# A change to a kernel

A Trainium2 kernel in Tile. Each change is traced through the code before it is run; then its result is given, and at the end why.

## The inputs

The reference program's inputs, by name, type and shape:

~~~text
x: float32 [8, 64, 512]
ctx_1024: float32 [8, 1601, 512]
mask_1x1xSxS2_ik0: int32 [1, 1, 64, 1601]
L0_xattn_Wq: float32 [512, 512]
L0_xattn_bq: float32 [512]
L0_xattn_Wk: float32 [512, 512]
L0_xattn_bk: float32 [512]
L0_xattn_Wv: float32 [512, 512]
L0_xattn_bv: float32 [512]
L0_xattn_Wo: float32 [512, 512]
L0_xattn_bo: float32 [512]
L0_attn_norm_w: float32 [512]
L0_attn_norm_b: float32 [512]
L0_attn_fast_in_w: float32 [2048, 512]
L0_attn_fast_conv_w: float32 [1024, 4]
L0_attn_fast_conv_b: float32 [1024]
L0_attn_fast_x_w: float32 [96, 1024]
L0_attn_fast_dtp_w: float32 [1024, 64]
L0_attn_fast_dtp_b: float32 [1024]
L0_attn_fast_A_log: float32 [1024, 16]
L0_attn_fast_D: float32 [1024]
L0_attn_fast_mout_w: float32 [512, 1024]
L0_attn_slow_in_w: float32 [2048, 512]
L0_attn_slow_conv_w: float32 [1024, 4]
L0_attn_slow_conv_b: float32 [1024]
L0_attn_slow_x_w: float32 [96, 1024]
L0_attn_slow_dtp_w: float32 [1024, 64]
L0_attn_slow_dtp_b: float32 [1024]
L0_attn_slow_A_log: float32 [1024, 16]
L0_attn_slow_D: float32 [1024]
L0_attn_slow_mout_w: float32 [512, 1024]
L0_attn_track_weights: float32 [2]
L0_attn_proj_w: float32 [512, 512]
L0_attn_proj_b: float32 [512]
L0_ffn_Wr: float32 [512, 8]
L0_ffn_br: float32 [8]
L0_ffn_W1: float32 [8, 512, 2048]
L0_ffn_b1: float32 [8, 2048]
L0_ffn_g1: float32 [8, 2048]
L0_ffn_be1: float32 [8, 2048]
L0_ffn_W2: float32 [8, 2048, 512]
L0_ffn_b2: float32 [8, 512]
L0_ffn_g2: float32 [8, 512]
L0_ffn_be2: float32 [8, 512]
~~~

## The kernel

This version passes the check below.

~~~python
import math
from contextlib import ExitStack
import concourse.bass as bass
import concourse.tile as tile
from concourse import mybir
from concourse.masks import make_identity
from concourse._compat import with_exitstack
F32 = mybir.dt.float32
I32 = mybir.dt.int32
AF = mybir.ActivationFunctionType
ALU = mybir.AluOpType
AX = mybir.AxisListType
PSUM = bass.MemoryType.PSUM
P = 128
B, S, D = 8, 64, 512
T = B * S
NT = T // P
ND = D // P
SK = 1601
H, HD = 16, 32
KC = (SK + P - 1) // P
SBLK = [(o, min(512, SK - o)) for o in range(0, SK, 512)]
DI, NS, R = 1024, 16, 64
NCH = DI // P
DCONV = 4
E, F = 8, 2048
NF = F // P
EPS = 1e-5
NEG = -1e10
_COLS = {}
_n = 0
for _name, _w in (
    [("bq", ND), ("bk", ND), ("nw", ND), ("nb", ND)]
    + [(f"{k}{t}", w) for t in range(2) for k, w in (("cw", NCH * DCONV), ("cb", NCH), ("dtb", NCH), ("D", NCH), ("Al", NCH * NS))]
    + [("b1", E * NF), ("g1", E * NF), ("be1", E * NF)]
):
    _COLS[_name] = (_n, _w)
    _n += _w
NVEC = _n
@with_exitstack
def perceiver_block(ctx: ExitStack, tc: tile.TileContext, a: dict, out: bass.AP):
    nc = tc.nc
    const = ctx.enter_context(tc.tile_pool(name="const", bufs=1))
    small = ctx.enter_context(tc.tile_pool(name="small", bufs=2))
    xr = const.tile([P, NT, D], F32, name="xr")
    nc.sync.dma_start(xr, a["x"].rearrange("(c p) d -> p c d", p=P))
    vec = const.tile([P, NVEC], F32, name="vec")
    nc.gpsimd.dma_start(vec, a["vec"])
    ident = const.tile([P, P], F32, name="ident")
    make_identity(nc, ident)
    eps = const.tile([P, 1], F32, name="eps")
    nc.gpsimd.memset(eps, EPS)
    one = const.tile([P, 1], F32, name="one")
    nc.gpsimd.memset(one, 1.0)
    mean_f = const.tile([P, P], F32, name="mean_f")
    nc.gpsimd.memset(mean_f, 1.0 / F)
    def col(name, i, n=1):
        o = _COLS[name][0] + i
        return vec[:, o : o + n]
    def rstd_of(var, n):
        std = small.tile([P, n], F32, tag=f"std{n}", name="std")
        nc.scalar.activation(std, var, AF.Sqrt, bias=eps)
        rs = small.tile([P, n], F32, tag=f"rs{n}", name="rs")
        nc.vector.reciprocal(rs, std)
        return rs
    def layernorm(dst, src):
        st = small.tile([P, NT, 6], F32, tag="lnst", name="lnst")
        mv = small.tile([P, NT, 2], F32, tag="lnmv", name="lnmv")
        for c in range(NT):
            nc.vector.bn_stats(st[:, c, :], src[:, c, :])
            nc.vector.bn_aggr(mv[:, c, :], st[:, c, :])
        rs = rstd_of(mv[:, :, 1], NT)
        for c in range(NT):
            nc.vector.tensor_scalar(
                dst[:, c, :], src[:, c, :], mv[:, c, 0:1], rs[:, c : c + 1], ALU.subtract, ALU.mult
            )
    def transposed(pool, dst, src, scale=None, bias=None):
        for m in range(ND):
            tp = pool.tile([P, NT, P], F32, tag="mm", name="tp")
            for c in range(NT):
                nc.tensor.transpose(tp[:, c, :], src[:, c, m * P : (m + 1) * P], ident)
            flat = tp.rearrange("p c x -> p (c x)")
            if scale is None:
                nc.vector.tensor_copy(dst[m], flat)
            else:
                nc.vector.tensor_scalar(dst[m], flat, scale(m), bias(m), ALU.mult, ALU.add)
    with tc.tile_pool(name="at1", bufs=1) as at1, tc.tile_pool(name="at2", bufs=2) as at2, tc.tile_pool(
        name="pa", bufs=2, space=PSUM
    ) as pa:
        wk = at1.tile([P, ND, D], F32, name="wk")
        wv = at1.tile([P, ND, D], F32, name="wv")
        wq = at1.tile([P, ND, D], F32, tag="wqo", name="wq")
        nc.sync.dma_start(wq, a["wq"].rearrange("(k p) e -> p k e", p=P))
        nc.gpsimd.dma_start(wk, a["wk"].rearrange("(k p) e -> p k e", p=P))
        nc.gpsimd.dma_start(wv, a["wv"].rearrange("(k p) e -> p k e", p=P))
        def load_ctx(b):
            tiles = []
            for k in range(ND):
                t = at1.tile([P, SK], F32, tag="ctx", bufs=6, name=f"ctx_{b}_{k}")
                nc.sync.dma_start(t, a["ctx"][b, k * P : (k + 1) * P, :])
                tiles.append(t)
            return tiles
        bv = at1.tile([P, D], F32, name="bv")
        nc.gpsimd.dma_start(bv, a["bv"].partition_broadcast(P))
        bo = at1.tile([P, D], F32, name="bo")
        nc.gpsimd.dma_start(bo, a["bo"].partition_broadcast(P))
        mset = at1.tile([P, SK], F32, name="mset")
        madd = at1.tile([P, SK], F32, name="madd")
        mint = at2.tile([P, SK], I32, tag="sc", name="mint")
        for hh in range(2):
            nc.gpsimd.dma_start(mint[hh * S : (hh + 1) * S, :], a["mask"])
        nc.vector.tensor_scalar(mset, mint, 0.0, None, ALU.not_equal)
        nc.vector.tensor_scalar(madd, mset, -1.0, -NEG, ALU.add, ALU.mult)
        qbd = at1.tile([P, ND, B, 2 * S], F32, name="qbd")
        nc.gpsimd.memset(qbd, 0.0)
        xn = at1.tile([P, NT, D], F32, tag="xn", name="xn")
        def vtile(name):
            return at1.tile([P, D], F32, tag="vt", bufs=KC + 4, name=name)
        xnT = [vtile(f"xnT{k}") for k in range(ND)]
        layernorm(xn, xr)
        transposed(pa, xnT, xn)
        for ec in range(ND):
            qp = pa.tile([P, T], F32, tag="mm", name="qp")
            for k in range(ND):
                nc.tensor.matmul(qp, wq[:, k, ec * P : (ec + 1) * P], xnT[k], start=(k == 0), stop=(k == ND - 1))
            for r in range(4):
                rows = slice(r * HD, (r + 1) * HD)
                hh = r % 2
                nc.vector.tensor_scalar(
                    qbd[rows, ec, :, hh * S : (hh + 1) * S],
                    qp[rows, :].rearrange("p (b s) -> p b s", b=B),
                    col("bq", ec)[rows, :],
                    None,
                    ALU.add,
                )
        def project_k(b, ctx_t, kts):
            for ec in range(ND):
                kt = at1.tile([P, SK], F32, tag="kt", bufs=5, name=f"kt_{b}_{ec}")
                kts.append(kt)
                for o, n in SBLK:
                    kp = pa.tile([P, 512], F32, tag="mm", name="kp")
                    for k in range(ND):
                        nc.tensor.matmul(
                            kp[:, :n],
                            wk[:, k, ec * P : (ec + 1) * P],
                            ctx_t[k][:, o : o + n],
                            start=(k == 0),
                            stop=(k == ND - 1),
                        )
                    nc.scalar.activation(kt[:, o : o + n], kp[:, :n], AF.Identity, bias=col("bk", ec))
                    yield
        def project_v(b, ctx_t, vts):
            for j in range(KC):
                n = min(P, SK - j * P)
                vt = vtile(f"vt_{b}_{j}")
                vts.append(vt)
                vp = pa.tile([P, D], F32, tag="mm", name="vp")
                for k in range(ND):
                    nc.tensor.matmul(
                        vp[:n, :], ctx_t[k][:, j * P : j * P + n], wv[:, k, :], start=(k == 0), stop=(k == ND - 1)
                    )
                nc.scalar.copy(vt[:n, :], vp[:n, :])
                yield
        oat = at1.tile([P, NT, D], F32, tag="xn", name="oat")
        def scores(b, hp, kts):
            ec, r0 = hp // 2, (hp % 2) * 2 * HD
            sc = at2.tile([P, SK], F32, tag="sc", name="sc")
            for o, n in SBLK:
                sp = pa.tile([P, 512], F32, tag="sp", name="sp")
                nc.tensor.matmul(
                    sp[:, :n], qbd[r0 : r0 + 2 * HD, ec, b, :], kts[ec][r0 : r0 + 2 * HD, o : o + n], start=True, stop=True
                )
                nc.vector.scalar_tensor_tensor(
                    sc[:, o : o + n], sp[:, :n], 1.0 / math.sqrt(HD), mset[:, o : o + n], ALU.mult, ALU.mult
                )
            mx = small.tile([P, 1], F32, tag="mx", name="mx")
            nc.vector.tensor_tensor_reduce(sc, sc, madd, 1.0, -3.0e38, ALU.add, ALU.max, mx)
            nmx = small.tile([P, 1], F32, tag="nmx", name="nmx")
            nc.vector.tensor_scalar(nmx, mx, -1.0, None, ALU.mult)
            sm = small.tile([P, 1], F32, tag="sm", name="sm")
            nc.scalar.activation(sc, sc, AF.Exp, bias=nmx, accum_out=sm)
            rsm = small.tile([P, 1], F32, tag="rsm", name="rsm")
            nc.vector.reciprocal(rsm, sm)
            return sc, rsm
        def values(b, hp, vts, sc, rsm):
            at = at2.tile([P, KC, P], F32, tag="at", name="at")
            for g in range(0, KC, 4):
                js = range(g, min(g + 4, KC))
                tp = pa.tile([P, 4, P], F32, tag="tp", name="atp")
                for j in js:
                    n = min(P, SK - j * P)
                    nc.tensor.transpose(tp[:n, j - g, :], sc[:, j * P : j * P + n], ident)
                full = [j for j in js if SK - j * P >= P]
                if full:
                    eng = nc.scalar.copy if g == 4 else nc.vector.tensor_copy
                    eng(at[:, g : g + len(full), :], tp[:, : len(full), :])
                for j in js:
                    if j not in full:
                        n = SK - j * P
                        nc.scalar.copy(at[:n, j, :], tp[:n, j - g, :])
            op = pa.tile([P, 2 * HD], F32, tag="op", name="op")
            for j in range(KC):
                n = min(P, SK - j * P)
                nc.tensor.matmul(
                    op,
                    at[:n, j, :],
                    vts[j][:n, hp * 2 * HD : (hp + 1) * 2 * HD],
                    start=(j == 0),
                    stop=(j == KC - 1),
                )
            for hh in range(2):
                h = 2 * hp + hh
                rows = slice(hh * S, (hh + 1) * S)
                nc.vector.scalar_tensor_tensor(
                    oat[(b % 2) * S : (b % 2 + 1) * S, b // 2, h * HD : (h + 1) * HD],
                    op[rows, hh * HD : (hh + 1) * HD],
                    rsm[rows, :],
                    bv[rows, h * HD : (h + 1) * HD],
                    ALU.mult,
                    ALU.add,
                )
        kts, vts, ctx_t = [], [], load_ctx(0)
        for _ in project_k(0, ctx_t, kts):
            pass
        for _ in project_v(0, ctx_t, vts):
            pass
        for b in range(B):
            last = b == B - 1
            nkts, nvts = [], []
            if not last:
                ctx_t = load_ctx(b + 1)
            kwork = iter(()) if last else project_k(b + 1, ctx_t, nkts)
            vwork = iter(()) if last else project_v(b + 1, ctx_t, nvts)
            pending = None
            for hp in range(H // 2):
                got = scores(b, hp, kts)
                for _ in range(2):
                    next(kwork, None)
                if pending is not None:
                    values(*pending)
                pending = (b, hp, vts, *got)
            for _ in range(4):
                next(vwork, None)
            values(*pending)
            for _ in vwork:
                pass
            kts, vts = nkts, nvts
        wo = at1.tile([P, ND, D], F32, tag="wqo", name="wo")
        nc.sync.dma_start(wo, a["wo"].rearrange("(k p) e -> p k e", p=P))
        oT = [vtile(f"oT{k}") for k in range(ND)]
        transposed(pa, oT, oat)
        for c in range(NT):
            ap_ = pa.tile([P, D], F32, tag="mm", name="ap")
            for k in range(ND):
                nc.tensor.matmul(ap_, oT[k][:, c * P : (c + 1) * P], wo[:, k, :], start=(k == 0), stop=(k == ND - 1))
            nc.vector.tensor_tensor(xr[:, c, :], xr[:, c, :], ap_, ALU.add)
            nc.gpsimd.tensor_tensor(xr[:, c, :], xr[:, c, :], bo, ALU.add)
    with tc.tile_pool(name="mb1", bufs=1) as mb1, tc.tile_pool(name="mb2", bufs=2) as mb2, tc.tile_pool(
        name="pm", bufs=2, space=PSUM
    ) as pm, tc.tile_pool(name="pc", bufs=1, space=PSUM) as pc:
        hn = [mb1.tile([P, T], F32, tag=f"hn{k}", name=f"hn{k}") for k in range(ND)]
        with tc.tile_pool(name="mbl", bufs=1) as mbl:
            l1 = mbl.tile([P, NT, D], F32, name="l1")
            layernorm(l1, xr)
            layernorm(l1, l1)
            transposed(pm, hn, l1, lambda m: col("nw", m), lambda m: col("nb", m))
        tw = mb1.tile([P, 2], F32, name="tw")
        nc.gpsimd.dma_start(tw, a["tw"].partition_broadcast(P))
        twm = small.tile([P, 1], F32, tag="twm", name="twm")
        nc.vector.tensor_reduce(twm, tw, AX.X, ALU.max, negate=True)
        tws = small.tile([P, 1], F32, tag="tws", name="tws")
        nc.scalar.activation(tw, tw, AF.Exp, bias=twm, accum_out=tws)
        twr = small.tile([P, 1], F32, tag="twr", name="twr")
        nc.vector.reciprocal(twr, tws)
        nc.vector.tensor_scalar(tw, tw, twr, None, ALU.mult)
        comb_ps = [pc.tile([P, T], F32, tag=f"comb{m}", name=f"comb_ps{m}") for m in range(ND)]
        for t, tr in enumerate(("fast", "slow")):
            xw = mb1.tile([P, NCH, R + 2 * NS], F32, tag="xw", name=f"xw{t}")
            nc.gpsimd.dma_start(xw, a[f"{tr}_x_w"].rearrange("(c p) e -> p c e", p=P))
            dtw = mb1.tile([R, DI], F32, tag="dtw", name=f"dtw{t}")
            nc.gpsimd.dma_start(dtw, a[f"{tr}_dtp_w"])
            an = mb1.tile([P, NCH * NS], F32, tag="an", name=f"an{t}")
            nc.scalar.activation(an, col(f"Al{t}", 0, NCH * NS), AF.Exp)
            nc.vector.tensor_scalar(an, an, -1.0, None, ALU.mult)
            xs, zs = [], []
            xd = pm.tile([P, T], F32, tag="yp", name=f"xd{t}")
            for half in range(2):
                for c2 in range(NCH // 2):
                    iw = mb1.tile([P, ND, 2 * P], F32, tag="iw", bufs=3, name="iw")
                    o = half * DI + c2 * 2 * P
                    nc.sync.dma_start(iw, a[f"{tr}_in_w"][:, o : o + 2 * P].rearrange("(k p) e -> p k e", p=P))
                    for u in range(2):
                        c = 2 * c2 + u
                        ip = pm.tile([P, T], F32, tag="mm", name="ip")
                        for k in range(ND):
                            nc.tensor.matmul(
                                ip, iw[:, k, u * P : (u + 1) * P], hn[k], start=(k == 0), stop=(k == ND - 1)
                            )
                        if half == 1:
                            z = mb1.tile([P, T], F32, tag="z", bufs=NCH, name=f"z{t}_{c}")
                            nc.scalar.activation(z, ip, AF.Silu)
                            zs.append(z)
                            continue
                        xp = mb2.tile([P, B, S + DCONV - 1], F32, tag="xp", name="xp")
                        nc.gpsimd.memset(xp[:, :, 0 : DCONV - 1], 0.0)
                        nc.scalar.copy(xp[:, :, DCONV - 1 :], ip.rearrange("p (b s) -> p b s", b=B))
                        cv = mb2.tile([P, B, S], F32, tag="cv", name="cv")
                        nc.vector.tensor_scalar(
                            cv, xp[:, :, 0:S], col(f"cw{t}", c * DCONV), col(f"cb{t}", c), ALU.mult, ALU.add
                        )
                        for j in range(1, DCONV):
                            nc.vector.scalar_tensor_tensor(
                                cv, xp[:, :, j : j + S], col(f"cw{t}", c * DCONV + j), cv, ALU.mult, ALU.add
                            )
                        x = mb1.tile([P, T], F32, tag="x", bufs=NCH, name=f"x{t}_{c}")
                        nc.scalar.activation(x, cv.rearrange("p b s -> p (b s)"), AF.Silu)
                        xs.append(x)
                        nc.tensor.matmul(xd[: R + 2 * NS, :], xw[:, c, :], x, start=(c == 0), stop=(c == NCH - 1))
            xdb = mb1.tile([R + 2 * NS, T], F32, tag="xdb", name=f"xdb{t}")
            nc.vector.tensor_copy(xdb, xd[: R + 2 * NS, :])
            bc = mb1.tile([P, 2 * NS, T], F32, tag="bc", name=f"bc{t}")
            for n in range(2 * NS):
                sel = mb2.tile([R + 2 * NS, P], F32, tag="sel", name="sel")
                nc.vector.tensor_copy(sel[R:, :], ident[R : R + 2 * NS, R + n : R + n + 1].to_broadcast([2 * NS, P]))
                bp = pm.tile([P, T], F32, tag="mm", name="bp")
                nc.tensor.matmul(bp, sel[R:, :], xdb[R:, :], start=True, stop=True)
                nc.scalar.copy(bc[:, n, :], bp)
            for c in range(NCH):
                dp = pm.tile([P, T], F32, tag="mm", name="dp")
                nc.tensor.matmul(dp, dtw[:, c * P : (c + 1) * P], xdb[:R, :], start=True, stop=True)
                v = mb2.tile([P, T], F32, tag="v", name="v")
                nc.vector.tensor_scalar(v, dp, col(f"dtb{t}", c), None, ALU.add)
                e = mb2.tile([P, T], F32, tag="e", name="e")
                nc.scalar.activation(e, v, AF.Abs)
                nc.scalar.activation(e, e, AF.Exp, scale=-1.0)
                lu = mb2.tile([P, T], F32, tag="lu", name="lu")
                nc.scalar.activation(lu, e, AF.Ln, bias=one)
                u1 = mb2.tile([P, T], F32, tag="u1", name="u1")
                nc.vector.tensor_scalar(u1, e, 1.0, -1.0, ALU.add, ALU.add)
                nc.gpsimd.tensor_tensor(u1, e, u1, ALU.subtract)
                nc.gpsimd.tensor_tensor(lu, lu, u1, ALU.add)
                dt = mb2.tile([P, T], F32, tag="v", name="dt")
                nc.vector.scalar_tensor_tensor(dt, v, 0.0, lu, ALU.max, ALU.add)
                du = mb2.tile([P, T], F32, tag="du", name="du")
                nc.gpsimd.tensor_tensor(du, dt, xs[c], ALU.mult)
                yp = pm.tile([P, T], F32, tag="yp", name="yp")
                for n in range(0, NS, 2):
                    da = mb2.tile([P, 2, T], F32, tag="da", name="da")
                    for j in range(2):
                        nc.scalar.activation(
                            da[:, j, :], dt, AF.Exp, scale=an[:, c * NS + n + j : c * NS + n + j + 1]
                        )
                    nc.gpsimd.memset(da.rearrange("p n (b s) -> p (n b) s", s=S)[:, :, 0:1], 0.0)
                    db = mb2.tile([P, 2, T], F32, tag="db", name="db")
                    nc.gpsimd.tensor_tensor(
                        db, du.rearrange("p (o s) -> p o s", o=1).to_broadcast([P, 2, T]), bc[:, n : n + 2, :], ALU.mult
                    )
                    hs = mb2.tile([P, 2, T], F32, tag="hs", name="hs")
                    nc.vector.tensor_tensor_scan(
                        hs.rearrange("p n s -> p (n s)"),
                        da.rearrange("p n s -> p (n s)"),
                        db.rearrange("p n s -> p (n s)"),
                        0.0,
                        ALU.mult,
                        ALU.add,
                    )
                    nc.vector.tensor_tensor(hs, hs, bc[:, NS + n : NS + n + 2, :], ALU.mult)
                    for j in range(2):
                        nc.tensor.matmul(yp, ident, hs[:, j, :], start=(n + j == 0), stop=(n + j == NS - 1))
                y = mb2.tile([P, T], F32, tag="y", name="y")
                nc.vector.scalar_tensor_tensor(y, xs[c], col(f"D{t}", c), yp, ALU.mult, ALU.add)
                nc.vector.scalar_tensor_tensor(y, y, tw[:, t : t + 1], zs[c], ALU.mult, ALU.mult)
                mo = mb2.tile([P, D], F32, tag="mo", name="mo")
                nc.sync.dma_start(mo, a[f"{tr}_mout_w"][c * P : (c + 1) * P, :])
                for m in range(ND):
                    nc.tensor.matmul(
                        comb_ps[m],
                        mo[:, m * P : (m + 1) * P],
                        y,
                        start=(t == 0 and c == 0),
                        stop=(t == 1 and c == NCH - 1),
                    )
        comb = [mb1.tile([P, T], F32, tag=f"hn{m}", name=f"comb{m}") for m in range(ND)]
        for m in range(ND):
            nc.vector.tensor_copy(comb[m], comb_ps[m])
        pb = mb2.tile([P, D], F32, tag="y", name="pb")
        nc.gpsimd.dma_start(pb, a["proj_b"].partition_broadcast(P))
        pw = [mb1.tile([P, D], F32, tag="z", bufs=NCH, name=f"pw{k}") for k in range(ND)]
        for k in range(ND):
            nc.sync.dma_start(pw[k], a["proj_w"][k * P : (k + 1) * P, :])
        for c in range(NT):
            pp = pm.tile([P, D], F32, tag="mm", name="pp")
            for k in range(ND):
                nc.tensor.matmul(pp, comb[k][:, c * P : (c + 1) * P], pw[k], start=(k == 0), stop=(k == ND - 1))
            nc.vector.tensor_tensor(xr[:, c, :], xr[:, c, :], pp, ALU.add)
            nc.gpsimd.tensor_tensor(xr[:, c, :], xr[:, c, :], pb, ALU.add)
    with tc.tile_pool(name="mo1", bufs=1) as mo1, tc.tile_pool(name="mo2", bufs=2) as mo2, tc.tile_pool(
        name="pe", bufs=2, space=PSUM
    ) as pe:
        xT = [mo1.tile([P, T], F32, name=f"xT{k}") for k in range(ND)]
        gate = mo1.tile([P, NT, E], F32, name="gate")
        def load_w(which, e, q):
            w = mo1.tile([P, ND, D], F32, tag=which, bufs=4, name=f"{which}_{e}_{q}")
            if which == "w1":
                src = a["w1"][e, :, q * D : (q + 1) * D]
            else:
                src = a["w2"][e, q * D : (q + 1) * D, :]
            nc.sync.dma_start(w, src.rearrange("(k p) f -> p k f", p=P))
            return w
        with tc.tile_pool(name="mor", bufs=1) as mor:
            l3 = mor.tile([P, NT, D], F32, name="l3")
            layernorm(l3, xr)
            transposed(pe, xT, l3)
            wr = mor.tile([P, ND, E], F32, name="wr")
            nc.gpsimd.dma_start(wr, a["wr"].rearrange("(k p) e -> p k e", p=P))
            br = mor.tile([P, E], F32, name="br")
            nc.gpsimd.dma_start(br, a["br"].partition_broadcast(P))
            iota = mor.tile([P, E], F32, name="iota")
            for i in range(E):
                nc.gpsimd.memset(iota[:, i : i + 1], float(i))
            def over_e(t):
                return t.rearrange("p (c o) -> p c o", o=1).to_broadcast([P, NT, E])
            def over_c(t):
                return t.rearrange("p (o e) -> p o e", o=1).to_broadcast([P, NT, E])
            def tiny(name):
                return mor.tile([P, NT], F32, name=name)
            def wide(name):
                return mor.tile([P, NT, E], F32, name=name)
            pr = wide("pr")
            for c in range(NT):
                rp = pe.tile([P, E], F32, tag="yp", name="rp")
                for k in range(ND):
                    nc.tensor.matmul(rp, xT[k][:, c * P : (c + 1) * P], wr[:, k, :], start=(k == 0), stop=(k == ND - 1))
                nc.vector.tensor_tensor(pr[:, c, :], br, rp, ALU.add)
            lm, ls = tiny("lm"), tiny("ls")
            nc.vector.tensor_reduce(lm, pr, AX.X, ALU.max)
            nc.vector.tensor_tensor(pr, pr, over_e(lm), ALU.subtract)
            nc.scalar.activation(pr, pr, AF.Exp)
            nc.vector.tensor_reduce(ls, pr, AX.X, ALU.add)
            nc.vector.reciprocal(ls, ls)
            nc.vector.tensor_tensor(pr, pr, over_e(ls), ALU.mult)
            hots, tops = [], []
            for i in range(2):
                m = tiny(f"top{i}")
                nc.vector.tensor_reduce(m, pr, AX.X, ALU.max)
                hot = wide(f"hot{i}")
                nc.vector.tensor_tensor(hot, pr, over_e(m), ALU.is_equal)
                nc.vector.scalar_tensor_tensor(hot, hot, -2.0 * E, over_c(iota), ALU.mult, ALU.add)
                first = tiny(f"first{i}")
                nc.vector.tensor_reduce(first, hot, AX.X, ALU.min)
                nc.vector.tensor_tensor(hot, hot, over_e(first), ALU.is_equal)
                if i == 0:
                    nc.vector.scalar_tensor_tensor(pr, hot, -4.0, pr, ALU.mult, ALU.add)
                hots.append(hot)
                tops.append(m)
            den = tiny("den")
            nc.vector.tensor_tensor(den, tops[0], tops[1], ALU.add)
            nc.vector.reciprocal(den, den)
            for i in range(2):
                nc.vector.tensor_tensor(tops[i], tops[i], den, ALU.mult)
                nc.vector.tensor_tensor(hots[i], hots[i], over_e(tops[i]), ALU.mult)
            nc.vector.tensor_tensor(gate, hots[0], hots[1], ALU.add)
        NQ = NF // 4
        def up(e, q, st):
            w = load_w("w1", e, q)
            h = mo1.tile([P, 4, T], F32, tag="h", bufs=8, name=f"h_{e}_{q}")
            for i in range(4):
                hp = pe.tile([P, T], F32, tag="mm", name="hp")
                for k in range(ND):
                    nc.tensor.matmul(hp, w[:, k, i * P : (i + 1) * P], xT[k], start=(k == 0), stop=(k == ND - 1))
                nc.scalar.activation(h[:, i, :], hp, AF.Relu, bias=col("b1", e * NF + q * 4 + i))
            s = mo2.tile([P, T], F32, tag="s", name="s")
            nc.vector.tensor_reduce(s, h.rearrange("p f t -> p t f"), AX.X, ALU.add)
            if q == 0:
                st["h"] = []
                st["mean"] = pe.tile([P, T], F32, tag="mean", name="mean")
            nc.tensor.matmul(st["mean"], mean_f, s, start=(q == 0), stop=(q == NQ - 1))
            st["h"].append(h)
        def center(e, q, st):
            h = st["h"][q]
            nc.vector.tensor_tensor(
                h, h, st["mean"].rearrange("p (o t) -> p o t", o=1).to_broadcast([P, 4, T]), ALU.subtract
            )
            sq = mo1.tile([P, 4, T], F32, tag="sq", name="sq")
            nc.scalar.activation(sq, h, AF.Square)
            s = mo2.tile([P, T], F32, tag="s", name="s2")
            nc.vector.tensor_reduce(s, sq.rearrange("p f t -> p t f"), AX.X, ALU.add)
            if q == 0:
                st["var"] = pe.tile([P, T], F32, tag="var", bufs=1, name="var")
            nc.tensor.matmul(st["var"], mean_f, s, start=(q == 0), stop=(q == NQ - 1))
        def scale(e, q, st):
            h = st["h"][q]
            if q == 0:
                st["rs"] = mo1.tile([P, T], F32, tag="rs", name="rsf")
                nc.scalar.activation(st["rs"], st["var"], AF.Sqrt, bias=eps)
                nc.vector.reciprocal(st["rs"], st["rs"])
            nc.vector.tensor_tensor(
                h, h, st["rs"].rearrange("p (o t) -> p o t", o=1).to_broadcast([P, 4, T]), ALU.mult
            )
            for i in range(4):
                f = e * NF + q * 4 + i
                nc.scalar.activation(h[:, i, :], h[:, i, :], AF.Identity, bias=col("be1", f), scale=col("g1", f))
        def down(e, st):
            rows = mo2.tile([P, 3, D], F32, tag="rows", name="rows")
            nc.gpsimd.dma_start(rows.rearrange("p r d -> p (r d)"), a["rows"][e].partition_broadcast(P))
            ws = [load_w("w2", e, q) for q in range(NQ)]
            for c in range(NT):
                yp = pe.tile([P, D], F32, tag="yp", name="yp2")
                for q in range(NQ):
                    for i in range(4):
                        nc.tensor.matmul(
                            yp,
                            st["h"][q][:, i, c * P : (c + 1) * P],
                            ws[q][:, i, :],
                            start=(q == 0 and i == 0),
                            stop=(q == NQ - 1 and i == 3),
                        )
                y = mo2.tile([P, D], F32, tag="y", name="ye")
                nc.vector.tensor_tensor(y, rows[:, 0, :], yp, ALU.add)
                nc.scalar.activation(y, y, AF.Relu)
                bs = small.tile([P, 6], F32, tag="bs", name="bs")
                nc.vector.bn_stats(bs, y)
                mv = small.tile([P, 2], F32, tag="mv", name="mv")
                nc.vector.bn_aggr(mv, bs)
                rs = rstd_of(mv[:, 1:2], 1)
                nc.vector.tensor_scalar(y, y, mv[:, 0:1], rs, ALU.subtract, ALU.mult)
                nc.gpsimd.tensor_tensor(y, y, rows[:, 1, :], ALU.mult)
                nc.gpsimd.tensor_tensor(y, y, rows[:, 2, :], ALU.add)
                nc.vector.scalar_tensor_tensor(xr[:, c, :], y, gate[:, c, e : e + 1], xr[:, c, :], ALU.mult, ALU.add)
                if e == E - 1:
                    nc.sync.dma_start(out[c * P : (c + 1) * P, :], xr[:, c, :])
        prev = None
        for e in range(E + 1):
            st = {}
            for q in range(NQ):
                if e < E:
                    up(e, q, st)
                if prev is not None:
                    part = center if q < 2 else scale
                    for i in (2 * (q % 2), 2 * (q % 2) + 1):
                        part(e - 1, i, prev)
            if prev is not None:
                down(e - 1, prev)
            prev = st
def kernel(**inputs):
    import numpy as np
    import concourse.bacc as bacc
    from concourse.bass_utils import run_bass_kernel_spmd
    i = {k: np.asarray(v) for k, v in inputs.items()}
    A, X, FF = "L0_attn_", "L0_xattn_", "L0_ffn_"
    def cols(v, n):
        v = v.reshape(n, P, -1)
        return v.transpose(1, 0, 2).reshape(P, -1)
    parts = [cols(i[X + "bq"], ND), cols(i[X + "bk"], ND), cols(i[A + "norm_w"], ND), cols(i[A + "norm_b"], ND)]
    for tr in ("fast_", "slow_"):
        for k in ("conv_w", "conv_b", "dtp_b", "D", "A_log"):
            parts.append(cols(i[A + tr + k], NCH))
    for k in ("b1", "g1", "be1"):
        parts.append(cols(i[FF + k], E * NF))
    arrays = {
        "x": i["x"].reshape(T, D),
        "ctx": i["ctx_1024"].transpose(0, 2, 1),
        "mask": i["mask_1x1xSxS2_ik0"].reshape(S, SK),
        "vec": np.concatenate(parts, axis=1),
        "rows": np.stack([i[FF + "b2"], i[FF + "g2"], i[FF + "be2"]], axis=1).reshape(E, 3 * D),
        "wq": i[X + "Wq"].T,
        "wk": i[X + "Wk"].T,
        "wv": i[X + "Wv"].T,
        "wo": i[X + "Wo"].T,
        "bv": i[X + "bv"],
        "bo": i[X + "bo"],
        "tw": i[A + "track_weights"],
        "proj_w": i[A + "proj_w"].T,
        "proj_b": i[A + "proj_b"],
        "wr": i[FF + "Wr"],
        "br": i[FF + "br"],
        "w1": i[FF + "W1"],
        "w2": i[FF + "W2"],
    }
    for tr in ("fast_", "slow_"):
        for k in ("in_w", "x_w", "dtp_w", "mout_w"):
            arrays[tr + k] = i[A + tr + k].T
    arrays = {f"in_{k}_dram": np.ascontiguousarray(v) for k, v in arrays.items()}
    nc = bacc.Bacc("TRN2", target_bir_lowering=False, num_devices=1)
    aps = {
        k[3:-5]: nc.dram_tensor(k, v.shape, mybir.dt.from_np(v.dtype), kind="ExternalInput").ap()
        for k, v in arrays.items()
    }
    out = nc.dram_tensor("out_0_dram", (T, D), F32, kind="ExternalOutput").ap()
    with tile.TileContext(nc) as tc:
        perceiver_block(tc, aps, out)
    r = run_bass_kernel_spmd(nc, [arrays], core_ids=[0])
    return r.results[0]["out_0_dram"].reshape(B, S, D)
~~~

## The check

Each version is built for the chip and then run in the instruction-level simulator with its race detector on. The run must end, and the outputs must be finite and agree with the reference within bounds. A version can fail by a data race, a semaphore race, a deadlock, NaN or inf, wrong values, a read of memory that it has not written, or a refusal by the build. The simulator fills memory that was never written with NaN and refuses most reads of bytes that still belong to an earlier tile. Tile gives a tile its slot at its first write; tiles of one tag take their slots in the order in which the code first writes them, while other ready work may be reordered; a deadlock over slots is found when the kernel is built. The race detector takes semaphore waits and drains, with what follows from them, as order. Queue order serves between TensorE's matmuls and transposes, except in the row-tile case below; on another engine it does not order a compute instruction's write after an earlier compute instruction's read, whatever the distance. It also counts as data races, when nothing orders them, two engines on one PSUM bank and 32-partition quadrant, reads included; two matmuls from different row tiles of one tiling mode into one bank and quadrant; and two Pool instructions in which different Q7 cores both read or both write the same 16 partitions, the cores being counted from each operand's start partition. A wait on an engine's compute instruction covers its earlier compute instructions. Most reads of SBUF or PSUM bytes last written under another tensor's name are refused, padding included.

## Change 1, to the kernel above

~~~diff
--- before.py
+++ after.py
@@ -3,7 +3,7 @@
 import concourse.bass as bass
 import concourse.tile as tile
 from concourse import mybir
-from concourse.masks import make_identity
+from concourse.masks import make_identity, make_upper_triangular
 from concourse._compat import with_exitstack
 F32 = mybir.dt.float32
 I32 = mybir.dt.int32
@@ -25,6 +25,8 @@
 DCONV = 4
 E, F = 8, 2048
 NF = F // P
+CAP = 192
+ROWS = -(-T // CAP) * CAP
 EPS = 1e-5
 NEG = -1e10
 _COLS = {}
@@ -84,6 +86,9 @@
                 nc.vector.tensor_copy(dst[m], flat)
             else:
                 nc.vector.tensor_scalar(dst[m], flat, scale(m), bias(m), ALU.mult, ALU.add)
+    dram = ctx.enter_context(tc.tile_pool(name="dram", bufs=1, space=bass.MemoryType.DRAM))
+    x_rows = dram.tile([E * ROWS, D], F32, name="x_rows")
+    y_rows = dram.tile([E * ROWS, D], F32, name="y_rows")
     with tc.tile_pool(name="at1", bufs=1) as at1, tc.tile_pool(name="at2", bufs=2) as at2, tc.tile_pool(
         name="pa", bufs=2, space=PSUM
     ) as pa:
@@ -93,6 +98,13 @@
         nc.sync.dma_start(wq, a["wq"].rearrange("(k p) e -> p k e", p=P))
         nc.gpsimd.dma_start(wk, a["wk"].rearrange("(k p) e -> p k e", p=P))
         nc.gpsimd.dma_start(wv, a["wv"].rearrange("(k p) e -> p k e", p=P))
+        z0 = at1.tile([P, ROWS * D // P // 8], F32, name="z0")
+        nc.gpsimd.memset(z0, 0.0)
+        def clear(e):
+            for rows in (x_rows, y_rows):
+                flat = rows[e * ROWS : (e + 1) * ROWS, :].rearrange("r d -> (r d)").rearrange("(p u x) -> p u x", p=P, u=8)
+                src = z0.rearrange("p (u x) -> p u x", u=1).to_broadcast([P, 8, ROWS * D // P // 8])
+                tc.keep_in_program_order(nc.scalar.dma_start(flat, src))
         def load_ctx(b):
             tiles = []
             for k in range(ND):
@@ -234,6 +246,8 @@
             pending = None
             for hp in range(H // 2):
                 got = scores(b, hp, kts)
+                if b == 2:
+                    clear(hp)
                 for _ in range(2):
                     next(kwork, None)
                 if pending is not None:
@@ -394,22 +408,32 @@
                 nc.tensor.matmul(pp, comb[k][:, c * P : (c + 1) * P], pw[k], start=(k == 0), stop=(k == ND - 1))
             nc.vector.tensor_tensor(xr[:, c, :], xr[:, c, :], pp, ALU.add)
             nc.gpsimd.tensor_tensor(xr[:, c, :], xr[:, c, :], pb, ALU.add)
-    with tc.tile_pool(name="mo1", bufs=1) as mo1, tc.tile_pool(name="mo2", bufs=2) as mo2, tc.tile_pool(
-        name="pe", bufs=2, space=PSUM
-    ) as pe:
-        xT = [mo1.tile([P, T], F32, name=f"xT{k}") for k in range(ND)]
-        gate = mo1.tile([P, NT, E], F32, name="gate")
-        def load_w(which, e, q):
-            w = mo1.tile([P, ND, D], F32, tag=which, bufs=4, name=f"{which}_{e}_{q}")
-            if which == "w1":
-                src = a["w1"][e, :, q * D : (q + 1) * D]
-            else:
-                src = a["w2"][e, q * D : (q + 1) * D, :]
-            nc.sync.dma_start(w, src.rearrange("(k p) f -> p k f", p=P))
-            return w
+    with ExitStack() as moe:
+        mo1 = moe.enter_context(tc.tile_pool(name="mo1", bufs=1))
+        pe = moe.enter_context(tc.tile_pool(name="pe", bufs=2, space=PSUM))
+        gates = [mo1.tile([P, NT], F32, name=f"gate{i}") for i in range(2)]
+        slots = [mo1.tile([P, NT], I32, name=f"slot{i}") for i in range(2)]
+        b2 = mo1.tile([P, E * ND], F32, name="b2")
+        nc.gpsimd.dma_start(b2, a["b2"])
+        most = mo1.tile([P, 1], I32, name="most")
+        def load_w1(e):
+            ws = []
+            for k in range(ND):
+                w = mo1.tile([P, F], F32, tag="w1", bufs=8, name=f"w1_{e}_{k}")
+                nc.sync.dma_start(w, a["w1"][e, k * P : (k + 1) * P, :])
+                ws.append(w)
+            return ws
+        def load_w2(e):
+            ws = []
+            for q in range(NQ):
+                w = mo1.tile([P, 4, D], F32, tag="w2", bufs=6, name=f"w2_{e}_{q}")
+                nc.sync.dma_start(w, a["w2"][e, q * D : (q + 1) * D, :].rearrange("(k p) f -> p k f", p=P))
+                ws.append(w)
+            return ws
         with tc.tile_pool(name="mor", bufs=1) as mor:
             l3 = mor.tile([P, NT, D], F32, name="l3")
             layernorm(l3, xr)
+            xT = [mor.tile([P, T], F32, name=f"xT{k}") for k in range(ND)]
             transposed(pe, xT, l3)
             wr = mor.tile([P, ND, E], F32, name="wr")
             nc.gpsimd.dma_start(wr, a["wr"].rearrange("(k p) e -> p k e", p=P))
@@ -418,6 +442,10 @@
             iota = mor.tile([P, E], F32, name="iota")
             for i in range(E):
                 nc.gpsimd.memset(iota[:, i : i + 1], float(i))
+            before = mor.tile([P, P], F32, name="before")
+            make_upper_triangular(nc, before, 1.0, diag=False)
+            ones = mor.tile([P, P], F32, name="ones")
+            nc.gpsimd.memset(ones, 1.0)
             def over_e(t):
                 return t.rearrange("p (c o) -> p c o", o=1).to_broadcast([P, NT, E])
             def over_c(t):
@@ -428,7 +456,7 @@
                 return mor.tile([P, NT, E], F32, name=name)
             pr = wide("pr")
             for c in range(NT):
-                rp = pe.tile([P, E], F32, tag="yp", name="rp")
+                rp = pe.tile([P, E], F32, tag="tp", name="rp")
                 for k in range(ND):
                     nc.tensor.matmul(rp, xT[k][:, c * P : (c + 1) * P], wr[:, k, :], start=(k == 0), stop=(k == ND - 1))
                 nc.vector.tensor_tensor(pr[:, c, :], br, rp, ALU.add)
@@ -453,95 +481,161 @@
                     nc.vector.scalar_tensor_tensor(pr, hot, -4.0, pr, ALU.mult, ALU.add)
                 hots.append(hot)
                 tops.append(m)
+            chose = wide("chose")
+            nc.vector.tensor_tensor(chose, hots[0], hots[1], ALU.add)
+            rank = pe.tile([P, NT, E], F32, tag="tp", name="rank")
+            for c in range(NT):
+                for c2 in range(c + 1):
+                    nc.tensor.matmul(
+                        rank[:, c, :], before if c2 == c else ones, chose[:, c2, :], start=(c2 == 0), stop=(c2 == c)
+                    )
+            count = pe.tile([P, E], F32, tag="tp", name="count")
+            for c in range(NT):
+                nc.tensor.matmul(count, ones, chose[:, c, :], start=(c == 0), stop=(c == NT - 1))
+            row = wide("row")
+            nc.vector.scalar_tensor_tensor(row, over_c(iota), float(ROWS), rank, ALU.mult, ALU.add)
+            for i in range(2):
+                at_row = wide(f"at_row{i}")
+                nc.vector.tensor_tensor(at_row, hots[i], row, ALU.mult)
+                slot_f = tiny(f"slot_f{i}")
+                nc.vector.tensor_reduce(slot_f, at_row, AX.X, ALU.add)
+                nc.vector.tensor_copy(slots[i], slot_f)
+            most_f = mor.tile([P, 1], F32, name="most_f")
+            nc.vector.tensor_reduce(most_f, count, AX.X, ALU.max)
+            nc.vector.tensor_copy(most, most_f)
+            for i in range(2):
+                for c in range(NT):
+                    nc.gpsimd.indirect_dma_start(
+                        x_rows, bass.IndirectOffsetOnAxis(ap=slots[i][:, c : c + 1], axis=0), l3[:, c, :], None
+                    )
             den = tiny("den")
             nc.vector.tensor_tensor(den, tops[0], tops[1], ALU.add)
             nc.vector.reciprocal(den, den)
             for i in range(2):
-                nc.vector.tensor_tensor(tops[i], tops[i], den, ALU.mult)
-                nc.vector.tensor_tensor(hots[i], hots[i], over_e(tops[i]), ALU.mult)
-            nc.vector.tensor_tensor(gate, hots[0], hots[1], ALU.add)
+                nc.vector.tensor_tensor(gates[i], tops[i], den, ALU.mult)
+        mo2 = moe.enter_context(tc.tile_pool(name="mo2", bufs=2))
         NQ = NF // 4
-        def up(e, q, st):
-            w = load_w("w1", e, q)
-            h = mo1.tile([P, 4, T], F32, tag="h", bufs=8, name=f"h_{e}_{q}")
-            for i in range(4):
-                hp = pe.tile([P, T], F32, tag="mm", name="hp")
+        PARTS = ((0, P), (P, CAP - P))
+        def fetch(e, s0):
+            xg = mo2.tile([P, 2, D], F32, tag="xg", name="xg")
+            for u, (o, n) in enumerate(PARTS):
+                nc.gpsimd.dma_start(xg[:n, u, :], x_rows[e * ROWS + s0 + o : e * ROWS + s0 + o + n, :])
+            xgT = mo2.tile([P, ND, CAP], F32, tag="xgT", name="xgT")
+            for k in range(0, ND, 2):
+                tp = pe.tile([P, 2, CAP], F32, tag="tp", name="xtp")
+                for j in range(2):
+                    for u, (o, n) in enumerate(PARTS):
+                        nc.tensor.transpose(
+                            tp[:, j, o : o + n], xg[:n, u, (k + j) * P : (k + j + 1) * P], ident[:n, :n]
+                        )
+                nc.vector.tensor_copy(xgT[:, k : k + 2, :], tp)
+            return xgT
+        def summed(which, st, hf, src):
+            s = mo2.tile([P, 4, CAP], F32, tag="s", name="s")
+            nc.vector.tensor_tensor(s, src[:, 0:4, :], src[:, 4:8, :], ALU.add)
+            nc.vector.tensor_tensor(s[:, 0:2, :], s[:, 0:2, :], s[:, 2:4, :], ALU.add)
+            if hf == 0:
+                st[which] = pe.tile([P, CAP], F32, tag=which, bufs=1, name=which)
+            for j in range(2):
+                nc.tensor.matmul(
+                    st[which], mean_f, s[:, j, :], start=(hf == 0 and j == 0), stop=(hf == 1 and j == 1)
+                )
+        def up(e, hf, st):
+            if hf == 0:
+                st["h"] = mo2.tile([P, NF, CAP], F32, tag="h", name="h")
+            h = st["h"]
+            for i in range(hf * NF // 2, (hf + 1) * NF // 2):
+                hp = pe.tile([P, CAP], F32, tag="mm", name="hp")
                 for k in range(ND):
-                    nc.tensor.matmul(hp, w[:, k, i * P : (i + 1) * P], xT[k], start=(k == 0), stop=(k == ND - 1))
-                nc.scalar.activation(h[:, i, :], hp, AF.Relu, bias=col("b1", e * NF + q * 4 + i))
-            s = mo2.tile([P, T], F32, tag="s", name="s")
-            nc.vector.tensor_reduce(s, h.rearrange("p f t -> p t f"), AX.X, ALU.add)
-            if q == 0:
-                st["h"] = []
-                st["mean"] = pe.tile([P, T], F32, tag="mean", name="mean")
-            nc.tensor.matmul(st["mean"], mean_f, s, start=(q == 0), stop=(q == NQ - 1))
-            st["h"].append(h)
-        def center(e, q, st):
-            h = st["h"][q]
+                    nc.tensor.matmul(
+                        hp, st["w1"][k][:, i * P : (i + 1) * P], st["xgT"][:, k, :], start=(k == 0), stop=(k == ND - 1)
+                    )
+                nc.scalar.activation(h[:, i, :], hp, AF.Relu, bias=col("b1", e * NF + i))
+            summed("mean", st, hf, h[:, hf * 8 : hf * 8 + 8, :])
+        def center(e, hf, st):
+            h = st["h"][:, hf * 8 : hf * 8 + 8, :]
             nc.vector.tensor_tensor(
-                h, h, st["mean"].rearrange("p (o t) -> p o t", o=1).to_broadcast([P, 4, T]), ALU.subtract
+                h, h, st["mean"].rearrange("p (o t) -> p o t", o=1).to_broadcast([P, 8, CAP]), ALU.subtract
             )
-            sq = mo1.tile([P, 4, T], F32, tag="sq", name="sq")
+            sq = mo1.tile([P, 8, CAP], F32, tag="sq", name="sq")
             nc.scalar.activation(sq, h, AF.Square)
-            s = mo2.tile([P, T], F32, tag="s", name="s2")
-            nc.vector.tensor_reduce(s, sq.rearrange("p f t -> p t f"), AX.X, ALU.add)
-            if q == 0:
-                st["var"] = pe.tile([P, T], F32, tag="var", bufs=1, name="var")
-            nc.tensor.matmul(st["var"], mean_f, s, start=(q == 0), stop=(q == NQ - 1))
-        def scale(e, q, st):
-            h = st["h"][q]
-            if q == 0:
-                st["rs"] = mo1.tile([P, T], F32, tag="rs", name="rsf")
+            summed("var", st, hf, sq)
+        def scale(e, hf, st):
+            h = st["h"][:, hf * 8 : hf * 8 + 8, :]
+            if hf == 0:
+                st["rs"] = mo1.tile([P, CAP], F32, tag="rs", name="rsf")
                 nc.scalar.activation(st["rs"], st["var"], AF.Sqrt, bias=eps)
                 nc.vector.reciprocal(st["rs"], st["rs"])
             nc.vector.tensor_tensor(
-                h, h, st["rs"].rearrange("p (o t) -> p o t", o=1).to_broadcast([P, 4, T]), ALU.mult
+                h, h, st["rs"].rearrange("p (o t) -> p o t", o=1).to_broadcast([P, 8, CAP]), ALU.mult
             )
-            for i in range(4):
-                f = e * NF + q * 4 + i
+            for i in range(8):
+                f = e * NF + hf * 8 + i
                 nc.scalar.activation(h[:, i, :], h[:, i, :], AF.Identity, bias=col("be1", f), scale=col("g1", f))
-        def down(e, st):
-            rows = mo2.tile([P, 3, D], F32, tag="rows", name="rows")
+        def down(e, s0, st):
+            ws = st["w2"]
+            yT = mo2.tile([P, ND, CAP], F32, tag="yT", bufs=1, name="yT")
+            for m in range(ND):
+                yp = pe.tile([P, CAP], F32, tag="yp", name="yp2")
+                for i in range(NF):
+                    nc.tensor.matmul(
+                        yp,
+                        ws[i // 4][:, i % 4, m * P : (m + 1) * P],
+                        st["h"][:, i, :],
+                        start=(i == 0),
+                        stop=(i == NF - 1),
+                    )
+                nc.scalar.activation(yT[:, m, :], yp, AF.Relu, bias=b2[:, e * ND + m : e * ND + m + 1])
+            rows = mo1.tile([P, 2, D], F32, tag="rows", name="rows")
             nc.gpsimd.dma_start(rows.rearrange("p r d -> p (r d)"), a["rows"][e].partition_broadcast(P))
-            ws = [load_w("w2", e, q) for q in range(NQ)]
-            for c in range(NT):
-                yp = pe.tile([P, D], F32, tag="yp", name="yp2")
-                for q in range(NQ):
-                    for i in range(4):
-                        nc.tensor.matmul(
-                            yp,
-                            st["h"][q][:, i, c * P : (c + 1) * P],
-                            ws[q][:, i, :],
-                            start=(q == 0 and i == 0),
-                            stop=(q == NQ - 1 and i == 3),
-                        )
+            for u, (o, n) in enumerate(PARTS):
+                tp = pe.tile([P, D], F32, tag="tp", name="ytp")
+                for m in range(ND):
+                    nc.tensor.transpose(tp[:n, m * P : (m + 1) * P], yT[:, m, o : o + n], ident)
+                bs = small.tile([P, 6], F32, tag="bs", name="bs")
+                nc.vector.bn_stats(bs[:n], tp[:n])
+                mv = small.tile([P, 2], F32, tag="mv", name="mv")
+                nc.vector.bn_aggr(mv[:n], bs[:n])
+                std = small.tile([P, 1], F32, tag="std1", name="std")
+                nc.scalar.activation(std[:n], mv[:n, 1:2], AF.Sqrt, bias=eps[:n])
+                rs = small.tile([P, 1], F32, tag="rs1", name="rs")
+                nc.vector.reciprocal(rs[:n], std[:n])
                 y = mo2.tile([P, D], F32, tag="y", name="ye")
-                nc.vector.tensor_tensor(y, rows[:, 0, :], yp, ALU.add)
-                nc.scalar.activation(y, y, AF.Relu)
-                bs = small.tile([P, 6], F32, tag="bs", name="bs")
-                nc.vector.bn_stats(bs, y)
-                mv = small.tile([P, 2], F32, tag="mv", name="mv")
-                nc.vector.bn_aggr(mv, bs)
-                rs = rstd_of(mv[:, 1:2], 1)
-                nc.vector.tensor_scalar(y, y, mv[:, 0:1], rs, ALU.subtract, ALU.mult)
-                nc.gpsimd.tensor_tensor(y, y, rows[:, 1, :], ALU.mult)
-                nc.gpsimd.tensor_tensor(y, y, rows[:, 2, :], ALU.add)
-                nc.vector.scalar_tensor_tensor(xr[:, c, :], y, gate[:, c, e : e + 1], xr[:, c, :], ALU.mult, ALU.add)
-                if e == E - 1:
-                    nc.sync.dma_start(out[c * P : (c + 1) * P, :], xr[:, c, :])
-        prev = None
-        for e in range(E + 1):
-            st = {}
-            for q in range(NQ):
+                nc.vector.tensor_scalar(y[:n], tp[:n], mv[:n, 0:1], rs[:n], ALU.subtract, ALU.mult)
+                nc.gpsimd.tensor_tensor(y[:n], y[:n], rows[:n, 0, :], ALU.mult)
+                nc.gpsimd.tensor_tensor(y[:n], y[:n], rows[:n, 1, :], ALU.add)
+                nc.gpsimd.dma_start(y_rows[e * ROWS + s0 + o : e * ROWS + s0 + o + n, :], y[:n])
+        def experts(starts):
+            prev = None
+            for e, s0 in [(e, s0) for e in range(E) for s0 in starts] + [(E, 0)]:
+                st = {}
                 if e < E:
-                    up(e, q, st)
+                    st["w1"] = load_w1(e)
+                    st["xgT"] = fetch(e, s0)
+                for hf in range(2):
+                    if e < E:
+                        up(e, hf, st)
+                    if prev is not None:
+                        for i in range(2):
+                            (center, scale)[hf](prev[0], i, prev[2])
                 if prev is not None:
-                    part = center if q < 2 else scale
-                    for i in (2 * (q % 2), 2 * (q % 2) + 1):
-                        part(e - 1, i, prev)
-            if prev is not None:
-                down(e - 1, prev)
-            prev = st
+                    prev[2]["w2"] = load_w2(prev[0])
+                    down(*prev)
+                prev = (e, s0, st)
+        experts((0,))
+        full = nc.values_load(
+            most[0:1, 0:1], min_val=0, max_val=T, skip_runtime_bounds_check_because="a count of T tokens"
+        )
+        with tc.If(full > CAP):
+            experts(tuple(range(CAP, T, CAP)))
+        for c in range(NT):
+            for i in range(2):
+                y = mo2.tile([P, D], F32, tag="yb", bufs=4, name="yb")
+                nc.gpsimd.indirect_dma_start(
+                    y, None, y_rows, bass.IndirectOffsetOnAxis(ap=slots[i][:, c : c + 1], axis=0)
+                )
+                nc.vector.scalar_tensor_tensor(xr[:, c, :], y, gates[i][:, c : c + 1], xr[:, c, :], ALU.mult, ALU.add)
+            nc.sync.dma_start(out[c * P : (c + 1) * P, :], xr[:, c, :])
 def kernel(**inputs):
     import numpy as np
     import concourse.bacc as bacc
@@ -562,7 +656,8 @@
         "ctx": i["ctx_1024"].transpose(0, 2, 1),
         "mask": i["mask_1x1xSxS2_ik0"].reshape(S, SK),
         "vec": np.concatenate(parts, axis=1),
-        "rows": np.stack([i[FF + "b2"], i[FF + "g2"], i[FF + "be2"]], axis=1).reshape(E, 3 * D),
+        "rows": np.stack([i[FF + "g2"], i[FF + "be2"]], axis=1).reshape(E, 2 * D),
+        "b2": cols(i[FF + "b2"], E * ND),
         "wq": i[X + "Wq"].T,
         "wk": i[X + "Wk"].T,
         "wv": i[X + "Wv"].T,
~~~

### Trace

1. Hunks in order.
 - Imports and constants: `CAP = 192`, `ROWS = 576`.
 - DRAM tiles `x_rows` and `y_rows`, [4608, 512] each.
 - `z0` [128, 288] in `at1`, and `clear(e)` on the scalar queue, called at `b == 2`.
 - MoE pools: `mo2` opens after `mor` closes. New tiles are `gates`, `slots`, `b2`, `most`; tags `w1` (8), `w2` (6), `tp`.
 - Routing: `before`, `ones`, `rank`, `count`, `slots`, then eight scatters.
 - Experts on 192 gathered rows: `fetch`, `summed`, `up`, `center`, `scale`, `down`; `mean` drops to `bufs=1`.
 - `tc.If(full > CAP)`, final gathers and output. Host side: `rows` loses b2, and `b2` gets its own array.

2. Clear shapes. One expert has 576*512 = 294912 elements = 128*8*288, and `z0` is broadcast to [128, 8, 288]. In `b == 2`, `hp` runs 0..7, which gives all eight experts for both DRAM tiles. Every row is therefore finite before any fetch, given that order is kept. `keep_in_program_order` is not printed; it wraps an ordinary traced DMA whose target is a Tile tile.

3. Does `z0` still fit in the attention phase? In bytes per partition, an SK tile is 6404, padded to 6432.
 - `at1`: wk, wv, wqo 24576; ctx 38592; bv, bo 4096; mset, madd 12864; qbd 16384; xn 8192; vt 17*2048 = 34816; kt 32160; z0 1152. Sum 172832.
 - `at2`: sc 12864, at 13312. Running sum 199008.
 - `const`: xr 8192, vec 768*4 = 3072, ident and mean_f 1024, eps and one 64. Running sum 211360.
 - `small`: lnst 192, lnmv 64, std4 and rs4 128, four softmax tags 256, three tw tags 192, std1 and rs1 128, bs and mv 128. Sum 1088.
 The total is 212448 against 208 KiB = 212992, leaving 544 bytes. It fits, narrowly; the Trainium skill (SBUF page) gives about 208 KiB usable.

4. MoE space. w1 65536, w2 49152, sq 6144, rs 768, rows 4096, b2 and tiny tiles under 400. `mo2`: xg 8192, xgT 6144, s 6144, h 24576, yT 3072, y 4096, yb 8192. With const and small this is about 199.9 kB, well below the limit. PSUM: tp 2, mm 2, yp 2, mean 1, var 1 = 8 banks. The largest tile is 2048 bytes, one bank.

5. Routing indices. `before` is strictly upper, so as lhsT it sums tokens k < m; for c2 < c `ones` adds whole earlier chunks. Chunk 0 has one matmul; chunk 3 has four. The groups share a bank, but each runs start to stop before the next, and their columns are disjoint. A later start clears has_written bits and leaves data, as the Trainium skill (PSUM page) states, so finished columns survive. If the scheduler interleaved two groups, partial sums would be lost; they write the same tile in traced order on TensorE, a shape `transposed` and the four-column tiles also take.

6. Are destination rows unique? `chose` adds two one-hots for different experts, since `pr` falls by 4 at the first choice. Rank within an expert is a distinct integer 0..511, and the row is `e*576 + rank`, at most 4543 < 4608. FP32 holds these exactly, so the int cast is exact. No index repeats, so the duplicate-scatter warning does not bite. `scalar_tensor_tensor` for `row` has only `rank` in PSUM.

7. DRAM ordering. Scatter names the whole `x_rows`, after eight clears; fetch reads row slices of it. `y_rows` is written in slices by `down`, then gathered whole. The queues differ (scalar, gpsimd), and position on one queue does not order a DMA's write before a later DMA's read or write of the same bytes. Both are pool tiles, so Tile derives completion waits from their accesses. The indirect builder's recorded region is not printed; the whole tile is passed.

8. `fetch`. PARTS are (0,128) and (128,64). For u=1 the DMA writes `xg[:64,1,:]`, and the transpose reads `xg[:n, ...]` with `ident[:n,:n]`; partitions 64..127 are never read. Outputs `tp[:, j, 0:128]` and `[128:192]` fill both j, so the copy reads no stale column. K=64 at row 0 and K=128 are different tiling modes, so the same-mode row tile rule is not met.

9. `mean` with `bufs=1`: does it deadlock? At e=1, `up(1,0)` writes the new mean before `center(0, ...)` is traced, and center reads the old one. The first write needs the slot back, which needs `center(0,0)` and `center(0,1)` subtractions. Those need only h of expert 0 and the old mean; neither needs anything from `up(1,0)`.

10. Could tag `s` (2) close the cycle? s(e1,0) takes one slot and is held by its waiting mean matmul; center's first s takes the other. The second center s waits, but both subtractions precede any s, touch neither `s` nor `sq`, and release mean. The matmul then runs and s frees. The scheduler may place ready work ahead of the blocked matmul, so this closes without a cycle. It costs overlap only.

11. Other tags. h (2): expert e and prev. w1 (8): two sets of four; set e+2 waits for up(e). w2 (6): the next set's q2 waits for down of the earlier expert, which needs only its own four. `var` (1): written in center, read in scale at hf=1, before the next center. `tp` pairs are evacuated at once. No cycle in any.

12. Arithmetic. w1[k] is D chunk k; h chunk i is F chunk i; w2 tile i//4 with slice i%4 is F chunk i. `b2` column `e*ND+m` matches `cols(..., E*ND)`. `summed` folds 8 chunks to 4 to 2, then two matmuls per half with start at hf=0,j=0 and stop at hf=1,j=1: four matmuls cover all 16 chunks. `center` squares after subtraction. ReLU comes before the second norm, as previously. g2 and be2 are `rows` 0 and 1.

13. `down` for u=1: transposes give `tp[:64, 512]`, and bn_stats, std, rs and y all use `[:n]`. GpSimd touches only SBUF y and rows, starting at partition 0, so core slices match. The Vector instructions take one PSUM tensor each.

14. Overflow. `most` is the largest expert count on every partition. When above 192, starts 192 and 384 cover rows up to 575 = ROWS-1. If not taken, every count is ≤ 192 and all gathered rows were written. Slots and weights inside the block come from the same tags, and each pass drains its own tiles. The lowering of `values_load` across engines is unseen.

15. Final sum: gather by slot, times `tops/den`, added to `xr` for two choices, then output after the second. It equals the old gated sum up to rounding.

16. Weighing: no certain fault appears. The riskiest items are the 544-byte slack and the single-buffer `mean`; the latter is closed by center's subtraction `st["mean"]...ALU.subtract`, which depends on no blocked tile. The riskiest new access is the indirect scatter over cleared `x_rows`, closed by its being a Tile-tracked tile with unique slots. The forecast is a pass.

Verdict before the run: it passes the check (chance of passing: 79 in 100).

### Result

The version passed the check. It also gave the right result on a Trainium2 chip.

## Why change 1 passed

A near version was refused by the build:

~~~text
ValueError: Not enough space for pool "mor" with 18.375 kb per partition, max_allocated=0 in MemoryType.SB. There was 12.6875 kb per partition left
  Pool allocated at kernel.py:429
  line 681, in kernel: perceiver_block(tc, aps, out)
~~~

From that version to this one:

~~~diff
--- before.py
+++ after.py
@@ -90,9 +90,4 @@
     x_rows = dram.tile([E * ROWS, D], F32, name="x_rows")
     y_rows = dram.tile([E * ROWS, D], F32, name="y_rows")
-    with tc.tile_pool(name="zero", bufs=1) as zero:
-        z0 = zero.tile([P, 2 * ROWS * D // P], F32, name="z0")
-        nc.gpsimd.memset(z0, 0.0)
-        for e in range(0, E, 2):
-            nc.scalar.dma_start(x_rows[e * ROWS : (e + 2) * ROWS, :].rearrange("(p r) d -> p (r d)", p=P), z0)
     with tc.tile_pool(name="at1", bufs=1) as at1, tc.tile_pool(name="at2", bufs=2) as at2, tc.tile_pool(
         name="pa", bufs=2, space=PSUM
@@ -104,4 +99,11 @@
         nc.gpsimd.dma_start(wk, a["wk"].rearrange("(k p) e -> p k e", p=P))
         nc.gpsimd.dma_start(wv, a["wv"].rearrange("(k p) e -> p k e", p=P))
+        z0 = at1.tile([P, ROWS * D // P // 8], F32, name="z0")
+        nc.gpsimd.memset(z0, 0.0)
+        def clear(e):
+            for rows in (x_rows, y_rows):
+                flat = rows[e * ROWS : (e + 1) * ROWS, :].rearrange("r d -> (r d)").rearrange("(p u x) -> p u x", p=P, u=8)
+                src = z0.rearrange("p (u x) -> p u x", u=1).to_broadcast([P, 8, ROWS * D // P // 8])
+                tc.keep_in_program_order(nc.scalar.dma_start(flat, src))
         def load_ctx(b):
             tiles = []
@@ -245,4 +247,6 @@
             for hp in range(H // 2):
                 got = scores(b, hp, kts)
+                if b == 2:
+                    clear(hp)
                 for _ in range(2):
                     next(kwork, None)
@@ -405,7 +409,7 @@
             nc.vector.tensor_tensor(xr[:, c, :], xr[:, c, :], pp, ALU.add)
             nc.gpsimd.tensor_tensor(xr[:, c, :], xr[:, c, :], pb, ALU.add)
-    with tc.tile_pool(name="mo1", bufs=1) as mo1, tc.tile_pool(name="mo2", bufs=2) as mo2, tc.tile_pool(
-        name="pe", bufs=2, space=PSUM
-    ) as pe:
+    with ExitStack() as moe:
+        mo1 = moe.enter_context(tc.tile_pool(name="mo1", bufs=1))
+        pe = moe.enter_context(tc.tile_pool(name="pe", bufs=2, space=PSUM))
         gates = [mo1.tile([P, NT], F32, name=f"gate{i}") for i in range(2)]
         slots = [mo1.tile([P, NT], I32, name=f"slot{i}") for i in range(2)]
@@ -510,4 +514,5 @@
             for i in range(2):
                 nc.vector.tensor_tensor(gates[i], tops[i], den, ALU.mult)
+        mo2 = moe.enter_context(tc.tile_pool(name="mo2", bufs=2))
         NQ = NF // 4
         PARTS = ((0, P), (P, CAP - P))
~~~

The choice that decides this fault is where the work pool of the expert phase opens. In the near version `mo2` was open together with `mo1` while routing ran in `mor`. The message gives 18.375 kb needed and 12.6875 left.

The printed shapes agree. `mor` adds up to 18816 bytes, exactly 18.375 KiB. `const` 12352, `small` 1088, `mo1` 125984 and `mo2` 60416 make 199840, which leaves 13152 of 212992. The message leaves 12992; the remaining 160 bytes are likely an allocation not printed.

Here `mo2 = moe.enter_context(...)` stands after the `with ... name="mor"` block, so the 60416 bytes of `mo2` and the 18816 of `mor` are never held together. Routing peaks at 158240 and the experts at 199840, before those 160. No line in `mor` uses an `mo2` tile, so the move is legal.

The rule comes from the message: a pool must fit beside the pools still open. The limit of about 208 KiB is on the Trainium skill's SBUF page.

The trace in hindsight. The forecast was right. Step 4 summed the expert phase, which comes to 199840 bytes, but never summed `mor` (18816) or asked what the position of `mo2` prevents; step 1 only noted that order. Steps 3, 9 and 10 carried the forecast. One clause of step 10 is false as written: the two subtractions do not precede any `s`, since `up(1, 0)` writes one before either and `center(0, 0)` writes another before the second subtraction; its conclusion stands, because neither subtraction uses `s` or `sq`. The 544 bytes of step 3 recount from the printed tiles; if the 160 unprinted bytes are held there too, likely 384 remain. The pass settles the fit and the single-buffer `mean` cycle. Steps 2, 7 and 14 rested on left-out builder lines: `keep_in_program_order`, the region of the indirect DMA, and `values_load`. Whether the check's input takes the `tc.If` branch is not shown.

To carry over. When a change adds tiles to a short-lived pool nested inside long-lived ones, sum each phase with every pool open at that point, and check whether a pool used only later opens after the nested one closes.
